# Setup and first-tile schedule of the GNN stage: node-feature weight split, first layernorm transpose and first product regrouped, with constants and helpers renamed or derived

A Trainium2 kernel in raw Bass, reviewed for correctness before it was run.

## The reference

~~~python
import numpy as np
import jax
import jax.numpy as jnp
def _softmax(x, axis=-1):
    return jax.nn.softmax(x, axis=axis)
def _gelu(x):
    return jax.nn.gelu(x, approximate=True)
def _silu(x):
    return jax.nn.silu(x)
def _sigmoid(x):
    return jax.nn.sigmoid(x)
def _layernorm(x, axis=-1, eps=1e-05):
    m = jnp.mean(x, axis=axis, keepdims=True)
    v = jnp.var(x, axis=axis, keepdims=True)
    return (x - m) / jnp.sqrt(v + eps)
def _scatter_add(tgt, idx, src, axis=0):
    return tgt.at[idx].add(src)
def _segment_sum(src, seg, n):
    return jax.ops.segment_sum(src, seg, n)
kernel_name = 'mk_gnn_ffn_d1_gnn_r8_6e35b1'
def setup_inputs(seed: int=0):
    np.random.seed(seed)
    _w = jnp.asarray
    def _rec_inputs():
        import jax
        import jax.numpy as jnp
        _gk = jax.random.key(seed)
        x = -0.0003019 + 1 * jax.random.normal(jax.random.fold_in(_gk, 1), (1250, 1024), jnp.float32)
        src = jax.random.randint(jax.random.fold_in(_gk, 2), (20000,), 0, 1250, jnp.int32)
        dst = jnp.minimum((1250 * jax.random.uniform(jax.random.fold_in(_gk, 3), (20000,)) ** 2.0).astype(jnp.int32), 9999)
        _o = jnp.argsort(dst, stable=True)
        src = src[_o]
        dst = dst[_o]
        return (x, src, dst)
    x, src, dst = _rec_inputs()
    def _L0_gnn_setup():
        import jax, jax.numpy as jnp
        import numpy as np
        N = 2500
        E = 40000
        D_IN = 1024
        D_OUT = 1024
        key = jax.random.key(seed)
        k1, k2, k3, k4 = jax.random.split(key, 4)
        x = jax.random.normal(k1, (N, D_IN), dtype=jnp.float32)
        edge_index = jax.random.randint(k2, (2, E), 0, N, dtype=jnp.int64)
        W = jax.random.normal(k3, (D_OUT, D_IN), dtype=jnp.float32) * (1.0 / np.sqrt(D_IN))
        b = jax.random.normal(k4, (D_OUT,), dtype=jnp.float32) * 0.01
        return {'x': x, 'edge_index': edge_index, 'W': W, 'b': b}
    _L0_gnn_all = _L0_gnn_setup()
    _L0_gnn_in = {k: v for k, v in _L0_gnn_all.items() if k in ('W', 'b')}
    del _L0_gnn_all
    def _L0_ffn_setup():
        import jax, jax.numpy as jnp
        import numpy as np
        EPS = 1e-05
        def _quantize(W):
            gamma = jnp.mean(jnp.abs(W))
            return jnp.clip(jnp.round(W / (gamma + EPS)), -1.0, 1.0)
        key = jax.random.key(seed)
        k_x, k_w1, k_b1, k_w2, k_b2 = jax.random.split(key, 5)
        n_embd = 1024
        d_ff = 4 * n_embd
        B, S = (4, 512)
        bound1 = 1.0 / np.sqrt(n_embd)
        bound2 = 1.0 / np.sqrt(d_ff)
        x = jax.random.normal(k_x, (B, S, n_embd), dtype=jnp.float32)
        W1 = jax.random.uniform(k_w1, (d_ff, n_embd), jnp.float32, -bound1, bound1)
        b1 = jax.random.uniform(k_b1, (d_ff,), jnp.float32, -bound1, bound1)
        W2 = jax.random.uniform(k_w2, (n_embd, d_ff), jnp.float32, -bound2, bound2)
        b2 = jax.random.uniform(k_b2, (n_embd,), jnp.float32, -bound2, bound2)
        return {'x': x, 'W1': W1, 'b1': b1, 'W2': W2, 'b2': b2}
    _L0_ffn_all = _L0_ffn_setup()
    _L0_ffn_in = {k: v for k, v in _L0_ffn_all.items() if k in ('W1', 'b1', 'W2', 'b2')}
    del _L0_ffn_all
    return {'x': x, 'src': src, 'dst': dst, 'L0_gnn_W': _L0_gnn_in['W'], 'L0_gnn_b': _L0_gnn_in['b'], 'L0_ffn_W1': _L0_ffn_in['W1'], 'L0_ffn_b1': _L0_ffn_in['b1'], 'L0_ffn_W2': _L0_ffn_in['W2'], 'L0_ffn_b2': _L0_ffn_in['b2']}
def reference(x, src, dst, L0_gnn_W, L0_gnn_b, L0_ffn_W1, L0_ffn_b1, L0_ffn_W2, L0_ffn_b2):
    import jax
    import jax.numpy as jnp
    def _L0_gnn_ref(x, edge_index, W, b):
        import jax, jax.numpy as jnp
        import numpy as np
        N = 2500
        E = 40000
        D_IN = 1024
        D_OUT = 1024
        num_nodes = x.shape[0]
        self_idx = jnp.arange(num_nodes, dtype=edge_index.dtype)
        ei = jnp.concatenate([edge_index, jnp.stack([self_idx, self_idx], axis=0)], axis=1)
        row, col = (ei[0], ei[1])
        h = jnp.einsum('nd,od->no', x, W) + b
        deg = jnp.zeros((num_nodes,), dtype=h.dtype).at[row].add(1.0)
        deg_inv_sqrt = deg ** (-0.5)
        norm = deg_inv_sqrt[row] * deg_inv_sqrt[col]
        msg = norm[:, None] * h[col]
        out = jax.ops.segment_sum(msg, row, num_segments=num_nodes)
        return out
    def _L0_ffn_ref(x, W1, b1, W2, b2):
        import jax, jax.numpy as jnp
        import numpy as np
        EPS = 1e-05
        def _quantize(W):
            gamma = jnp.mean(jnp.abs(W))
            return jnp.clip(jnp.round(W / (gamma + EPS)), -1.0, 1.0)
        Wq1 = _quantize(W1)
        Wq2 = _quantize(W2)
        h = jax.nn.relu(jnp.einsum('bsd,fd->bsf', x, Wq1) + b1)
        out = jnp.einsum('bsf,df->bsd', h, Wq2) + b2
        return out
    edge_index = jnp.stack([src, dst])
    x = x + _L0_gnn_ref(_layernorm(x, axis=-1), edge_index, L0_gnn_W, L0_gnn_b)
    x = x + _L0_ffn_ref(_layernorm(x, axis=-1)[None], L0_ffn_W1, L0_ffn_b1, L0_ffn_W2, L0_ffn_b2)[0]
    return x
_drawn_inputs = setup_inputs
def setup_inputs(seed=0):
    import zlib
    import numpy as np
    out = dict(_drawn_inputs(seed))
    spreads = {}
    factors = {'L0_gnn_b': 7.337, 'L0_ffn_b1': 64.0, 'L0_ffn_b2': 64.0}
    for name, (base, spread) in spreads.items():
        noise = np.random.default_rng([zlib.crc32(name.encode()), seed]).standard_normal(out[name].shape)
        drawn = base * np.exp(spread * noise) if base else spread * noise
        out[name] = jnp.asarray(drawn.astype(out[name].dtype))
    for name, factor in factors.items():
        out[name] = (out[name] * factor).astype(out[name].dtype)
    return out
~~~

## The kernel before

This version passed the check below.

Parts that the change does not touch are left out, as marked.

~~~python
from contextlib import ExitStack
import concourse.bass as bass
from concourse import mybir
F32 = mybir.dt.float32
F16 = mybir.dt.float16
BF16 = mybir.dt.bfloat16
F8 = mybir.dt.float8e4
I32 = mybir.dt.int32
ALU = mybir.AluOpType
ACT = mybir.ActivationFunctionType
AX = mybir.AxisListType
P = 128
NODES = 1250
EDGES = 20000
D = 1024
F = 4096
TILE = 125
NT = NODES // TILE
ET = EDGES // TILE
GROUP = 4
EG = ET // GROUP
KD = D // P
KF = F // P
HALF = D // 2
EPS = 1e-5
LNS = float(2 ** 10)
TOP = float(2 ** 14)
EXACT16 = 2048
DIGIT = 256.0
DIGIT_MAX = 127
EXPONENT = 0x7F800000
ROUND = 12582912.0
THIRD = 417
THIRDS = 3
COLS = THIRD * THIRDS
SLOT_S, SLOT_D = THIRD + 1, TILE + 1
SLOTS = 4 * GROUP
MAX_STEPS = EG // 2
FIELD_BITS = 7
FIELD = 2 ** FIELD_BITS
SHIFT = NT * MAX_STEPS + 2 * NT
BLOCKS = ((0, 500), (500, 500), (1000, 250))
WCH = D
NCH = D * F // (P * WCH)
WG_LOADS = 4
WG_K = KD // WG_LOADS
AMID, AFTER = range(2), range(2, KD)
WG_TURN = 3
WG_BEFORE = 6
RAW = 3
LOW = 32
HIGH = -(-NODES // LOW)
DEG_TILES = 32
DEG_CHUNKS = ET // DEG_TILES
A_WG = 2 * KD * NODES
A_SIZE = A_WG + 2 * KD * D
A_SRC = 4 * KD * TILE
A_DST = A_SRC + (SLOTS + 1) * SLOT_S
A_DIGITS = A_DST + SLOTS * SLOT_D + SLOTS % 2
B_H = 0
B_C = 2 * NT * D
B_CLO = B_C + NT * COLS
B_IOTA = B_CLO + NT * COLS // 2 + 1
B_IDX = B_IOTA + THIRD + 1
B_IOTA_DST = B_IDX + 2 * 4 * (ET + NT)
B_REST = B_IOTA_DST + TILE * GROUP
B_W2 = 0
B_HID = KF * D // 2
B_SIZE = B_HID + KF * 2 * BLOCKS[0][1]
TURN_BANK, H_BANK, C_BANK, SUM_BANK = 0, 2, 4, 7
AGG_BANKS = (4, 2)
UP_BANKS = (6, 7, 2, 3)
DOWN_BANKS = (4, 0)
def gnn_ffn(nc, x, src_t, dst_t, dst_g, wg_t, bg, w1_t, b1, w2_t, b2, out):
    ctx = ExitStack()
    with ctx:
        def sb(name, shape, dt):
            return ctx.enter_context(nc.sbuf_tensor(name, shape, dt))
        def sem(name):
            return ctx.enter_context(nc.semaphore(name))
# ... lines 81 to 94 left out
        ps = ctx.enter_context(nc.psum_tensor("ps", [P, 8, 512], F32))
        x1b = nc.dram_tensor("x1b", (NODES, D), F32).ap()
        degrees = nc.dram_tensor("degrees", (HIGH * LOW, 1), F32).ap()
# ... lines 98 to 132 left out
        tile_start = area_b[:, b_run + 8 * (NT + 1):b_run + 8 * (NT + 1) + 2 * NT].bitcast(F32)
        idx_i = ev[:, 0, 0:2 * ET].bitcast(I32)
        idx_g = ev[:, 0, 2 * ET:2 * ET + EDGES // EG].bitcast(I32)
        src_f = ev[:, 1, ET:2 * ET + NT]
        w2q = area_b[:, B_W2:B_HID].bitcast(F8).rearrange("p (f n) -> p f n", f=KF)
        hid = area_b[:, B_HID:B_SIZE].rearrange("p (f s n) -> p f s n", f=KF, s=2)
        entry = sb("entry", [P, NT + 1], F32)
        def col(a, n=1):
            return small[:, a:a + n]
        edge_max, edge_min = col(0), col(1)
        rel_a, rel_b = col(2, NT), col(12, NT)
        votes, voted = col(22, 2 * NT), col(42, 2 * NT)
        deg, dinv = col(62, NT), col(72, NT)
        h_scale, out_scale = rel_a, rel_b
        peak, peak_all = col(82), col(83)
        deg_max = col(1)
        sumsq, root, bound, back = col(84, 3), col(87, 3), col(90, 3), col(93, 3)
        stats = sb("stats", [P, 2, 12], F32)
        mean_var = sb("mean_var", [P, 2, 2], F32)
        std = sb("std", [P, 2], F32)
        rstd = sb("rstd", [P, 2], F32)
        eps = sb("eps", [P, 1], F32)
        part = sb("part", [P, 4], F32)
        wg_sq = sb("wg_sq", [P, WG_LOADS], F32)
        scal = sb("scal", [P, 16], F32)
        s_w = scal[:, 0:1]
        s_hq = scal[:, 1:2]
        s_hid = scal[:, 2:3]
        i_w, i_hq, i_hid = scal[:, 3:4], scal[:, 4:5], scal[:, 5:6]
        s_psum_h = scal[:, 6:7]
        s_psum_hid = scal[:, 7:8]
        thr = scal[:, 8:10]
        edges_in, bg_in, b1_in, b2_in = sem("edges_in"), sem("bg_in"), sem("b1_in"), sem("b2_in")
        wg_in = [sem(f"wg_in{s}") for s in range(WG_LOADS)]
        x_in = [sem("x_in0"), sem("x_in1")]
        raw_in = [sem(f"raw_in{r}") for r in range(RAW + 3)]
        iota_done, pcol_done, votes_in, votes_done = sem("iota_done"), sem("pcol_done"), sem("votes_in"), sem("votes_done")
        consts_done, table_done = sem("consts_done"), sem("table_done")
        squares_done, squares_in, squares_sum = sem("squares_done"), sem("squares_in"), sem("squares_sum")
        sumsq_done, root_done, scales_done = sem("sumsq_done"), sem("root_done"), sem("scales_done")
        eps_set, deg_stored, deg_in = sem("eps_set"), sem("deg_stored"), sem("deg_in")
        wg_hi_done, wg_done = sem("wg_hi_done"), sem("wg_done")
        hot_done, hot_used = sem("hot_done"), sem("hot_used")
        deg_done, deg_root, peak_in, peak_done, degrees_done = (
# ... lines 177 to 216 left out
        SUMS = [7] * 6 + [6] * 3 + [4]
        QUANTS = [3] * 8 + [2, 1]
        EARLY = sum(QUANTS)
# ... lines 220 to 232 left out
        def chunk_src(n):
            w, m = n // NCH, n % NCH
            if w:
                return w2_t[m * P:(m + 1) * P, :]
            q, k = m // KD, m % KD
            return w1_t[k * P:(k + 1) * P, q * WCH:(q + 1) * WCH]
        def wait_chunk(eng, kind, n):
            at = place[kind, n]
            eng.wait_ge(raw_in[slot_of[at]], 16 * slot_use[at])
            return stages[slot_of[at]]
        def quantised(n):
            w, m = n // NCH, n % NCH
            if w:
                return w2q[:, m, :]
            q, k = m // KD, m % KD
            return w1q[:, k, q * WCH:(q + 1) * WCH]
        def BESIDE(f):
            return min(EARLY + 1 + -(-f * (2 * NCH - EARLY) // KF), 2 * NCH)
        block = ctx.enter_context(nc.Block())
        def store_out(sp, i):
            sp.wait_ge(out_done, i + 3)
            sp.dma_start(out[i * TILE:(i + 1) * TILE, :], ev[0:TILE, i % 2, :]).then_inc(stored[i % 2], 16)
        @block.sync
        def _(sp):
            sent = [0]
            def load_chunk():
# ... lines 259 to 266 left out
            def load_x(k):
# ... lines 268 to 272 left out
                sp.dma_start(xt[0:TILE, k % 2, :], x[t * TILE:(t + 1) * TILE, :]).then_inc(x_in[k % 2], 16)
            sp.dma_start(idx_i[0:TILE, 0:ET], src_t).then_inc(edges_in, 16)
            sp.dma_start(idx_i[0:TILE, ET:2 * ET], dst_t).then_inc(edges_in, 16)
            sp.dma_start(idx_g[0:EG, :], dst_g).then_inc(edges_in, 16)
            for s in range(WG_LOADS):
# ... lines 278 to 285 left out
            sp.wait_ge(deg_done, 1)
            sp.dma_start(degrees.rearrange("(p n) o -> p (n o)", n=LOW), deg_rows[:, :]).then_inc(deg_stored, 16)
            sp.wait_ge(deg_stored, 16)
            sp.dma_start(deg[0:TILE, :].unsqueeze(2), degrees[0:NODES, :].rearrange("(t p) o -> p t o", p=TILE),
                         allow_slow_non_contiguous=True).then_inc(deg_in, 16)
            for t in range(NT):
                if t == 0:
                    load_x(2)
                for n in range(SUMS[t]):
                    if n == 3 and t < NT - 1:
                        load_x(t + 3)
                    load_chunk()
            sp.wait_ge(h_out, NT)
            sp.dma_start(brow[:, :], b2.partition_broadcast(P)).then_inc(b2_in, 16)
            for i in range(NT):
# ... lines 301 to 321 left out
        def _(pool):
            nc.gpsimd.iota(tile_start[:, :], pattern=[[TILE, NT]], base=0, channel_multiplier=0,
                           allow_small_or_imprecise_dtypes=True).then_inc(pcol_done, 1)
            nc.gpsimd.iota(pcol[:, :], pattern=[[1, 1]], base=0, channel_multiplier=1,
                           allow_small_or_imprecise_dtypes=True).then_inc(pcol_done, 1)
            nc.gpsimd.iota(iota[:, :], pattern=[[1, THIRD]], base=0, channel_multiplier=0,
                           allow_small_or_imprecise_dtypes=True).then_inc(iota_done, 1)
            nc.gpsimd.iota(iota_dst[:, :, :], pattern=[[1, TILE], [0, GROUP]], base=0, channel_multiplier=0,
                           allow_small_or_imprecise_dtypes=True)
            nc.gpsimd.iota(iota_rep[:, :, :], pattern=[[1, HIGH], [0, DEG_TILES]], base=0, channel_multiplier=0,
                           allow_small_or_imprecise_dtypes=True).then_inc(iota_done, 1)
            pool.wait_ge(votes_in, 1)
            nc.gpsimd.partition_all_reduce(voted, votes, P, bass.bass_isa.ReduceOp.max).then_inc(votes_done, 1)
            pool.wait_ge(peak_in, 1)
            nc.gpsimd.partition_all_reduce(peak_all, peak, P, bass.bass_isa.ReduceOp.max).then_inc(peak_done, 1)
            def ln_low(k):
                pool.wait_ge(turned_hi, k + 1)
                nc.gpsimd.tensor_tensor(
                    norm(k, 1), xn[:, k % 2, 0:KD * TILE].rearrange("p (b n) -> p b n", b=KD),
                    norm(k, 0), ALU.subtract).then_inc(ln_done, 1)
            def h_parts(t):
                pool.wait_ge(h_scaled, t + 1)
                nc.gpsimd.tensor_copy(h[0:TILE, 0, t, :], ev[0:TILE, t % 2, :]).then_inc(h_hi, 1)
                pool.wait_ge(h_hi, t + 1)
                nc.gpsimd.tensor_tensor(h[0:TILE, 1, t, :], ev[0:TILE, t % 2, :], h[0:TILE, 0, t, :],
                                        ALU.subtract).then_inc(h_ready, 1)
            for k in range(KD):
                pool.wait_ge(wg_hi_done, k + 1)
                nc.gpsimd.tensor_tensor(wg[:, 1, k, :], wg_raw[:, k, :], wg[:, 0, k, :],
                                        ALU.subtract).then_inc(wg_done, 1)
                if k == WG_TURN:
                    ln_low(0)
            pool.wait_ge(degrees_done, 1)
            largest = load_peak(pool)
            for t in range(NT):
                if 1 <= t < NT - 1:
                    h_parts(t - 1)
                with pool.If(largest <= DIGIT_MAX):
                    pool.wait_ge(c_split, t + 1)
                    nc.gpsimd.tensor_tensor(digits[0:TILE, t % 2, 1, :], digits[0:TILE, t % 2, 1, :],
                                            ct[0:TILE, t, THIRD:2 * THIRD], ALU.subtract).then_inc(c_low, 1)
                if t + 1 < NT:
                    ln_low(t + 1)
            h_parts(NT - 2)
            h_parts(NT - 1)
            pool.wait_ge(b2_in, 16)
            for i in range(NT):
                if i == NT - 1:
                    ln_low(NT + i - 1)
                pool.wait_ge(xn_done, NT + i + 1)
                nc.gpsimd.tensor_tensor(ev[0:TILE, i % 2, :], ev[0:TILE, i % 2, :], brow[0:TILE, :],
                                        ALU.add).then_inc(x1b_done, 1)
                pool.wait_ge(x1b_done, i + 1)
                pool.dma_start(x1b[i * TILE:(i + 1) * TILE, :], ev[0:TILE, i % 2, :]).then_inc(x1b_stored[i % 2], 16)
                if 1 <= i < NT - 1:
                    ln_low(NT + i - 1)
            ln_low(2 * NT - 1)
        @block.scalar
        def _(act):
            def ln_std(k):
                act.wait_ge(var_done, k + 1)
                nc.scalar.activation(std[0:TILE, k % 2:k % 2 + 1], mean_var[0:TILE, k % 2, 1:2], ACT.Sqrt,
                                     scale=LNS ** -2, bias=eps[0:TILE, :]).then_inc(std_done, 1)
            def ln_hi(k):
                act.wait_ge(turned, k + 1)
                turned_ps = ps[:, TURN_BANK:TURN_BANK + 2, 0:4 * TILE]
                nc.scalar.activation(xn[:, k % 2, 0:KD * TILE].rearrange("p (a n) -> p a n", a=2), turned_ps, ACT.Copy)
                if k == NT:
                    act.wait_ge(h_done, NT)
                nc.scalar.activation(norm(k, 0).rearrange("p (a b) n -> p a b n", a=2),
                                     turned_ps.rearrange("p a (b n) -> p a b n", b=4),
# ... lines 393 to 395 left out
            for s in range(WG_LOADS):
                act.wait_ge(wg_in[s], 16)
                nc.scalar.activation(wg_junk[:, s * WG_K * D:(s + 1) * WG_K * D],
                                     wg_raw[:, s * WG_K:(s + 1) * WG_K, :].rearrange("p k n -> p (k n)"),
                                     ACT.Square, accum_out=wg_sq[:, s:s + 1]).then_inc(squares_done, 1)
            act.wait_ge(b1_in, 16)
            nc.scalar.activation(wg_junk[:, KD * D:KD * D + KF], b1s[:, :], ACT.Square,
                                 accum_out=part[:, 2:3]).then_inc(squares_done, 1)
            act.wait_ge(bg_in, 16)
            nc.scalar.activation(wg_junk[:, KD * D + KF:KD * D + KF + D], brow[:, :], ACT.Square,
                                 accum_out=part[:, 3:4]).then_inc(squares_done, 1)
            act.wait_ge(sumsq_done, 1)
            nc.scalar.activation(root, sumsq, ACT.Sqrt).then_inc(root_done, 1)
            ln_std(0)
            act.wait_ge(scales_done, 1)
            for k in range(KD):
                if k == WG_TURN:
                    ln_hi(0)
                if k == WG_BEFORE:
                    act.wait_ge(deg_in, 16)
                    nc.scalar.activation(dinv[0:TILE, :], deg[0:TILE, :], ACT.Sqrt).then_inc(deg_root, 1)
                nc.scalar.activation(wg[:, 0, k, :], wg_raw[:, k, :], ACT.Copy, scale=s_w).then_inc(wg_scaled, 1)
                act.wait_ge(wg_scaled, 2 * k + 1)
                nc.scalar.activation(wg_raw[:, k, :], wg_raw[:, k, :], ACT.Copy, scale=s_w).then_inc(wg_scaled, 1)
                act.wait_ge(wg_scaled, 2 * k + 2)
                act.sem_inc(wg_hi_done, 1)
            ln_std(1)
            def sum_chunks(first, number):
                for n in range(first, first + number):
                    chunk = wait_chunk(act, "sum", n)
                    nc.scalar.activation(chunk, chunk, ACT.Abs,
                                         accum_out=wabs[:, n // NCH, n % NCH:n % NCH + 1]).then_inc(w_summed, 1)
            def h_scale_up(t):
                act.wait_ge(h_out, t + 1)
                nc.scalar.activation(ev[0:TILE, t % 2, :], ev[0:TILE, t % 2, :], ACT.Copy,
                                     scale=h_scale[0:TILE, t:t + 1]).then_inc(h_scaled, 1)
# ... lines 432 to 460 left out
            def signs(m):
                w = m // NCH
                if m == 0:
                    act.wait_ge(thr_done, 1)
                    act.wait_ge(h_done, NT)
                if m == NCH:
                    act.wait_ge(thr_done, 2)
# ... lines 468 to 471 left out
            for i in range(NT):
# ... lines 473 to 476 left out
                if i >= 1:
                    ln_hi(NT + i - 1)
            def hid_high(before, f, u, number):
                act.wait_ge(up_done, before + 1)
                act.wait_ge(relu_free, before + 1)
                r = relu_tile(u, number)
                nc.scalar.activation(r, ps[:, UP_BANKS[u], 0:number].unsqueeze(1), ACT.Relu,
                                     scale=s_psum_hid, bias=b1s[:, bass.ds(f, 1)]).then_inc(up_free, 1)
                act.wait_ge(up_free, before + 5)
                nc.scalar.activation(hid[:, bass.ds(f, 1), 0, 0:number], r, ACT.Copy).then_inc(hid_hi, 1)
            for b, (first, number) in enumerate(BLOCKS):
                if b:
                    act.wait_ge(down_done, first // TILE)
                if b == 0:
                    for f in range(KF):
                        while m < min(BESIDE(f + 1), 2 * NCH):
                            signs(m)
                            m += 1
                        if f == 2:
                            ln_hi(2 * NT - 1)
                        if f == 0 or f == 2:
                            act.wait_ge(ln_done, 2 * NT - 1 + f // 2)
                        hid_high(f, f, f % 4, number)
                else:
                    with act.Fori(0, KF // 4) as q:
# ... lines 502 to 504 left out
        def _(dve):
# ... lines 506 to 545 left out
            def ln_apply(k):
# ... lines 547 to 549 left out
                if k >= 2:
                    dve.wait_ge(ln_done, k - 1)
                rows = xt[0:TILE, s, :] if k < NT else ev[0:TILE, s, :]
                nc.vector.tensor_scalar(xn[0:TILE, s, :], rows, mean_var[0:TILE, s, 0:1], rstd[0:TILE, s:s + 1],
                                        ALU.subtract, ALU.mult).then_inc(xn_done, 1)
            dve.wait_ge(iota_done, 2)
            nc.vector.tensor_scalar(ident[:, :], iota[:, 0:P], pcol[:, :], None, ALU.is_equal)
            nc.vector.tensor_scalar(ident16[:, :], iota[:, 0:P], pcol[:, :], None,
                                    ALU.is_equal).then_inc(consts_done, 1)
            settle(nc.vector.tensor_scalar(src_value[0:TILE, 0:ET], src_f[0:TILE, 0:ET], 1.0 / LOW, 0.5 / LOW - 0.5,
                                           ALU.mult, ALU.add))
            settle(nc.vector.tensor_scalar(src_hi[0:TILE, :], src_value[0:TILE, 0:ET], ROUND, -ROUND, ALU.add, ALU.add))
            settle(nc.vector.scalar_tensor_tensor(src_lo[0:TILE, :], src_hi[0:TILE, :], -float(LOW),
                                                  src_f[0:TILE, 0:ET], ALU.mult, ALU.add))
            def degree_chunk(c):
                for hots, part_of in ((hot_lo, src_lo), (hot_hi, src_hi)):
                    n = hots.shape[2]
                    last = nc.vector.tensor_tensor(
                        hots[0:TILE, c, :, :], iota_rep[0:TILE, 0:n, :],
                        part_of[0:TILE, c * DEG_TILES:(c + 1) * DEG_TILES].unsqueeze(1).broadcast_to(
                            (TILE, n, DEG_TILES)), ALU.is_equal)
                last.then_inc(hot_done, 1)
            def square_sums():
                dve.wait_ge(squares_done, WG_LOADS + 2)
                nc.vector.tensor_copy(part[:, 1:2], part[:, 2:3])
                nc.vector.tensor_reduce(part[:, 0:1], wg_sq[:, :], AX.X, ALU.add).then_inc(squares_in, 1)
            for c in range(DEG_CHUNKS):
                degree_chunk(c)
# ... lines 578 to 582 left out
            settle(nc.vector.tensor_reduce(deg_max[0:HIGH, :], deg_rows[0:HIGH, :], AX.X, ALU.max))
            nc.vector.tensor_copy(peak[0:HIGH, :], deg_max[0:HIGH, :]).then_inc(peak_in, 1)
            dve.wait_ge(votes_done, 1)
            last_group, first_group = voted[:, 0:NT], voted[:, NT:2 * NT]
# ... lines 587 to 594 left out
            settle(nc.vector.tensor_scalar(rel_b, steps_all, 0.5, 0.25, ALU.mult, ALU.add))
            nc.vector.memset(run[:, :, :, :], 0.0)
            settle(nc.vector.tensor_scalar(rel_b, rel_b, ROUND, -ROUND, ALU.add, ALU.add))
            nc.vector.tensor_copy(run[:, 0, 0, 1:NT + 1], rel_b)
            settle(nc.vector.tensor_tensor(run[:, 0, 1, 1:NT + 1], steps_all, rel_b, ALU.subtract))
            a, shift = 0, 1
            while shift <= NT:
                nc.vector.tensor_copy(run[:, 1 - a, :, 0:shift], run[:, a, :, 0:shift])
                settle(nc.vector.tensor_tensor(run[:, 1 - a, :, shift:NT + 1], run[:, a, :, shift:NT + 1],
                                               run[:, a, :, 0:NT + 1 - shift], ALU.add))
                a, shift = 1 - a, 2 * shift
            settle(nc.vector.tensor_scalar(first_group, first_group, float(SHIFT), None, ALU.add))
            nc.vector.memset(entry[:, NT:NT + 1], 0.0)
            settle(nc.vector.scalar_tensor_tensor(entry[:, 0:NT], run[:, a, 0, 0:NT], -2.0, first_group,
                                                  ALU.mult, ALU.add))
            settle(nc.vector.scalar_tensor_tensor(entry[:, :], entry[:, :], float(FIELD), run[:, a, 0, :], ALU.mult, ALU.add))
            nc.vector.scalar_tensor_tensor(small_i[:, 0:NT + 1], entry[:, :], float(FIELD), run[:, a, 1, :],
                                           ALU.mult, ALU.add).then_inc(table_done, 1)
            settle(nc.vector.tensor_scalar(src_third[0:TILE, :], src_f[0:TILE, :], float(THIRD), None, ALU.is_ge))
            settle(nc.vector.tensor_scalar(src_col[0:TILE, :], src_f[0:TILE, :], 2.0 * THIRD, None, ALU.is_ge))
            nc.vector.tensor_scalar(src_value[0:TILE, :], src_third[0:TILE, :], 1.0 - 1.0 / DIGIT, 1.0 / DIGIT,
                                    ALU.mult, ALU.add)
            settle(nc.vector.tensor_tensor(src_third[0:TILE, :], src_third[0:TILE, :], src_col[0:TILE, :], ALU.add))
            settle(nc.vector.scalar_tensor_tensor(src_value[0:TILE, :], src_col[0:TILE, :], DIGIT - 1.0,
                                                  src_value[0:TILE, :], ALU.mult, ALU.add))
            settle(nc.vector.scalar_tensor_tensor(src_col[0:TILE, :], src_third[0:TILE, :], -float(THIRD),
                                                  src_f[0:TILE, :], ALU.mult, ALU.add))
            square_sums()
            ln_stats(0)
            dve.wait_ge(squares_sum, 1)
            nc.vector.tensor_copy(sumsq[:, 0:2], ps[:, H_BANK + 1, 0:2])
            nc.vector.tensor_copy(sumsq[:, 2:3], part[:, 3:4]).then_inc(sumsq_done, 1)
            dve.wait_ge(root_done, 1)
            settle(nc.vector.scalar_tensor_tensor(root[:, 2:3], root[:, 0:1], D ** 0.5, root[:, 2:3],
# ... lines 629 to 646 left out
            def weight_sum(w):
                dve.wait_ge(w_summed, NCH * (w + 1))
                nc.vector.tensor_reduce(part[:, w:w + 1], wabs[:, w, :], AX.X, ALU.add).then_inc(w_sum_in, 1)
            def threshold(w):
                dve.wait_ge(w_sum, w + 1)
# ... lines 652 to 654 left out
            def h_leave(t):
                dve.wait_ge(h_done, t + 1)
                if t == 0:
                    dve.wait_ge(bg_in, 16)
                if t >= 2:
                    dve.wait_ge(h_ready, t - 1)
                for b in range(2):
                    last = nc.vector.scalar_tensor_tensor(
                        ev[0:TILE, t % 2, b * HALF:(b + 1) * HALF], ps[0:TILE, H_BANK + b, :], s_psum_h[0:TILE, :],
                        brow[0:TILE, b * HALF:(b + 1) * HALF], ALU.mult, ALU.add)
                last.then_inc(h_out, 1)
            def one_hots(base, start, end, s, waited):
                with dve.Fori(start, end) as step:
# ... lines 668 to 689 left out
            for t in range(NT):
                if t:
                    dve.drain().then_inc(moved, 1)
                    dve.wait_ge(moved, 2 * t)
                nc.vector.tensor_scalar(dst_rel[0:TILE, :], dst_16[0:TILE, :], -float(t * TILE), None,
                                        ALU.add).then_inc(moved, 1)
                dve.wait_ge(moved, 2 * t + 1)
# ... lines 697 to 699 left out
                        one_hots(base[s], before[s], end[s], s, 0)
                with dve.If(largest > DIGIT_MAX):
                    for r in range(THIRDS):
                        n = THIRDS * t + r
                        dve.drain().then_inc(masked, 1)
                        dve.wait_ge(masked, 2 * n + 1)
                        nc.vector.tensor_scalar(src_value[0:TILE, :], src_third[0:TILE, :], float(r), None,
                                                ALU.is_equal).then_inc(masked, 1)
                        dve.wait_ge(masked, 2 * n + 2)
                        self_hot(THIRDS * t + r)
                        for s in range(2):
                            one_hots(base[s], before[s], end[s], s, passes_before(before[s], end[s], r))
                if t == 0:
                    dve.wait_ge(deg_root, 1)
                    settle(nc.vector.reciprocal(dinv[0:TILE, :], dinv[0:TILE, :]))
                    nc.vector.tensor_scalar(h_scale[0:TILE, :], dinv[0:TILE, :], s_hq[0:TILE, :], None, ALU.mult)
                    settle(nc.vector.tensor_scalar(out_scale[0:TILE, :], dinv[0:TILE, :], i_hq[0:TILE, :], None, ALU.mult))
                    ln_stats(1)
                    ln_apply(1)
# ... lines 719 to 752 left out
            def quantise(m):
                w, chunk = m // NCH, stages[slot_of[place["quant", m]]]
                dve.wait_ge(w_sign, m + 1)
                nc.vector.scalar_tensor_tensor(quantised(m), chunk, thr[:, w:w + 1], quantised(m),
                                               ALU.is_gt, ALU.min, saturate=False).then_inc(w_quant, 1)
            m = 0
            for i in range(NT):
# ... lines 760 to 776 left out
                if i == 1:
                    threshold(1)
            def hid_low(before, f, u, number):
                dve.wait_ge(hid_hi, before + 1)
                nc.vector.tensor_tensor(hid[:, bass.ds(f, 1), 1, 0:number], relu_tile(u, number),
                                        hid[:, bass.ds(f, 1), 0, 0:number], ALU.subtract).then_inc(relu_free, 1)
            for b, (first, number) in enumerate(BLOCKS):
                if b == 0:
                    for f in range(KF):
                        while m < BESIDE(f):
                            quantise(m)
                            m += 1
                        hid_low(f, f, f % 4, number)
                    while m < 2 * NCH:
                        quantise(m)
                        m += 1
                else:
                    with dve.Fori(0, KF // 4) as q:
                        for u in range(4):
# ... lines 796 to 809 left out
        def _(pe):
# ... lines 811 to 816 left out
            pe.wait_ge(consts_done, 1)
            for c in range(ET):
                chunk, n = c // DEG_TILES, c % DEG_TILES
                if n == 0:
                    pe.wait_ge(hot_done, chunk + 1)
                last = nc.tensor.matmul(ps[0:HIGH, SUM_BANK, 0:LOW], hot_hi[0:TILE, chunk, :, n],
                                        hot_lo[0:TILE, chunk, :, n], start=(c == 0), stop=(c == ET - 1))
                if c % DEG_TILES == DEG_TILES - 1:
                    last.then_inc(hot_used, 1)
                if c == ET - 1:
                    pe.wait_ge(squares_in, 1)
                    nc.tensor.matmul(ps[:, H_BANK + 1, 0:2], ones[:, :], part[:, 0:2], start=True,
                                     stop=True).then_inc(squares_sum, 1)
            def turn(k):
                pe.wait_ge(xn_done, k + 1)
                if k >= 1:
                    pe.wait_ge(turned_hi, k)
                for b in range(KD):
                    last = nc.tensor.transpose(ps[:, TURN_BANK + b // 4, (b % 4) * TILE:(b % 4 + 1) * TILE],
                                               xn[0:TILE, k % 2, b * P:(b + 1) * P], ident[0:TILE, 0:TILE])
                last.then_inc(turned, 1)
            turn(0)
            pe.wait_ge(table_done, 1)
            def first_product(t, ks=range(KD)):
                if ks[0] == 0:
                    pe.wait_ge(ln_done, t + 1)
                    if t >= 1:
                        pe.wait_ge(h_out, t)
                for k in ks:
                    if t == 0:
                        pe.wait_ge(wg_done, k + 1)
                    for s, v in ((0, 0), (0, 1), (1, 0)):
                        for c in range(2):
                            last = nc.tensor.matmul(ps[0:TILE, H_BANK + c, :], ln_r[:, t % 2, s, k, :],
                                                    wg[:, v, k, c * HALF:(c + 1) * HALF],
                                                    start=(k == 0 and s == 0 and v == 0),
                                                    stop=(k == KD - 1 and s == 1))
                if ks[-1] == KD - 1:
                    last.then_inc(h_done, 1)
            before = [0, 0]
            _, end = load_tile(pe, 1)
            pe.wait_ge(degrees_done, 1)
            largest = load_peak(pe)
            def self_counts(n, bank):
                pe.wait_ge(self_done, n + 1)
                nc.tensor.matmul(ps[0:TILE, bank, 0:THIRD], ident16[0:TILE, 0:TILE], one_self[0:TILE, :],
                                 start=True, stop=False, skip_group_check=True).then_inc(self_used, 1)
            def edge_counts(start, end, s, waited, bank):
                with pe.Fori(start, end) as step:
                    for v in range(2):
                        pe.wait_ge(hot[s][v], waited + step + 1)
                        for g in range(GROUP):
                            slot = (2 * s + v) * GROUP + g
                            last = nc.tensor.matmul(ps[0:TILE, bank, 0:THIRD], one_dst[0:TILE, 2 * s + v, :, g],
                                                    one_src[0:TILE, slot, :], start=False, stop=False,
                                                    skip_group_check=True)
                        last.then_inc(hot_free[s][v], 1)
            for t in range(NT):
                with pe.If(largest <= DIGIT_MAX):
                    if t >= 3:
                        pe.wait_ge(c_out, t - 2)
                    self_counts(t, C_BANK + t % 3)
                    for s in range(2):
                        edge_counts(before[s], end[s], s, 0, C_BANK + t % 3)
                        if t == s == 0:
                            first_product(0, AMID)
                with pe.If(largest > DIGIT_MAX):
                    if t >= 1:
                        pe.wait_ge(c_hi, t)
                        pe.wait_ge(c_out, t)
                    for r in range(THIRDS):
                        self_counts(THIRDS * t + r, C_BANK + r)
                        for s in range(2):
                            edge_counts(before[s], end[s], s, passes_before(before[s], end[s], r), C_BANK + r)
                    if t == 0:
                        first_product(0, AMID)
                pe.drain().then_inc(c_done, 1)
                if t == 0:
                    first_product(0, AFTER)
                if t + 1 < NT:
                    turn(t + 1)
                if t:
                    first_product(t)
                if t + 1 < NT:
                    before, end = end, load_tile(pe, t + 2)[1]
            def weight_total(w):
                pe.wait_ge(w_sum_in, w + 1)
                nc.tensor.matmul(ps[:, SUM_BANK, w:w + 1], ones[:, :], part[:, w:w + 1], start=True,
                                 stop=True).then_inc(w_sum, 1)
            weight_total(0)
            def aggregate(i, counts, j, start, stop):
# ... lines 908 to 930 left out
            aggregate_tiles(0, range(NT - 1))
            pe.wait_ge(h_out, NT)
            aggregate_tiles(1, range(NT - 1))
            pe.wait_ge(h_ready, NT)
# ... lines 935 to 944 left out
            for b, (first, number) in enumerate(BLOCKS):
                if b == 0:
                    pe.wait_ge(ln_done, NT + number // TILE)
                if b == 1:
                    pe.wait_ge(ln_done, 2 * NT)
                for f in range(KF):
                    pe.wait_ge(up_free, b * KF + f + 1)
# ... lines 952 to 955 left out
                    if b == 0 and f % (WCH // P) == 0:
                        pe.wait_ge(w_quant, KD * (f * P // WCH + 1))
                    for k in range(KD):
                        for s in range(2):
# ... lines 960 to 963 left out
                if b == 0:
                    pe.wait_ge(w_quant, 2 * NCH - 4)
                tiles = range(first // TILE, (first + number) // TILE)
                for i in tiles:
# ... lines 968 to 970 left out
                    for f in range(KF):
                        if i == tiles[0] and f == KF - 4:
                            pe.wait_ge(relu_free, 4 + KF * (b + 1))
                            if b == 0:
                                pe.wait_ge(w_quant, 2 * NCH)
                        for s in range(2):
                            for c in range(2):
# ... lines 978 to 983 left out
_INS = ["x", "src_t", "dst_t", "dst_g", "wg_t", "bg", "w1_t", "b1", "w2_t", "b2"]
def kernel(x, src, dst, L0_gnn_W, L0_gnn_b, L0_ffn_W1, L0_ffn_b1, L0_ffn_W2, L0_ffn_b2):
# ... lines 986 to 1002 left out
    args = [nc.dram_tensor(n, arrays[n].shape, mybir.dt.from_np(arrays[n].dtype), kind="ExternalInput").ap()
            for n in _INS]
    out = nc.dram_tensor("out", (NODES, D), F32, kind="ExternalOutput").ap()
# ... lines 1006 to 1009 left out
~~~

## The change

The change simplifies the start of the GNN stage. Each engine now finishes all eight slices of the weight split before it handles the first transposed layernorm tile, and the tensor engine runs the first product of tile 0 in one piece after that tile's edge counts instead of in two pieces. `THIRD` is derived rather than written out, an unused scalar view is dropped, `BESIDE` becomes `quantised_by`, and repeated expressions get names. The arithmetic and the layout of memory stay the same.

~~~diff
--- before.py
+++ after.py
@@ -29,24 +29,22 @@
 DIGIT = 256.0
 DIGIT_MAX = 127
 EXPONENT = 0x7F800000
 ROUND = 12582912.0
-THIRD = 417
 THIRDS = 3
+THIRD = -(-NODES // THIRDS)
 COLS = THIRD * THIRDS
 SLOT_S, SLOT_D = THIRD + 1, TILE + 1
 SLOTS = 4 * GROUP
 MAX_STEPS = EG // 2
 FIELD_BITS = 7
 FIELD = 2 ** FIELD_BITS
-SHIFT = NT * MAX_STEPS + 2 * NT
+SHIFT = NT * (MAX_STEPS + 2)
 BLOCKS = ((0, 500), (500, 500), (1000, 250))
 WCH = D
 NCH = D * F // (P * WCH)
 WG_LOADS = 4
 WG_K = KD // WG_LOADS
-AMID, AFTER = range(2), range(2, KD)
-WG_TURN = 3
 WG_BEFORE = 6
 RAW = 3
 LOW = 32
 HIGH = -(-NODES // LOW)
@@ -144,9 +142,9 @@
         votes, voted = col(22, 2 * NT), col(42, 2 * NT)
         deg, dinv = col(62, NT), col(72, NT)
         h_scale, out_scale = rel_a, rel_b
         peak, peak_all = col(82), col(83)
-        deg_max = col(1)
+        deg_max = edge_min
         sumsq, root, bound, back = col(84, 3), col(87, 3), col(90, 3), col(93, 3)
         stats = sb("stats", [P, 2, 12], F32)
         mean_var = sb("mean_var", [P, 2, 2], F32)
         std = sb("std", [P, 2], F32)
@@ -157,9 +155,9 @@
         scal = sb("scal", [P, 16], F32)
         s_w = scal[:, 0:1]
         s_hq = scal[:, 1:2]
         s_hid = scal[:, 2:3]
-        i_w, i_hq, i_hid = scal[:, 3:4], scal[:, 4:5], scal[:, 5:6]
+        i_hq, i_hid = scal[:, 4:5], scal[:, 5:6]
         s_psum_h = scal[:, 6:7]
         s_psum_hid = scal[:, 7:8]
         thr = scal[:, 8:10]
         edges_in, bg_in, b1_in, b2_in = sem("edges_in"), sem("bg_in"), sem("b1_in"), sem("b2_in")
@@ -245,9 +243,9 @@
             if w:
                 return w2q[:, m, :]
             q, k = m // KD, m % KD
             return w1q[:, k, q * WCH:(q + 1) * WCH]
-        def BESIDE(f):
+        def quantised_by(f):
             return min(EARLY + 1 + -(-f * (2 * NCH - EARLY) // KF), 2 * NCH)
         block = ctx.enter_context(nc.Block())
         def store_out(sp, i):
             sp.wait_ge(out_done, i + 3)
@@ -333,8 +331,12 @@
             pool.wait_ge(votes_in, 1)
             nc.gpsimd.partition_all_reduce(voted, votes, P, bass.bass_isa.ReduceOp.max).then_inc(votes_done, 1)
             pool.wait_ge(peak_in, 1)
             nc.gpsimd.partition_all_reduce(peak_all, peak, P, bass.bass_isa.ReduceOp.max).then_inc(peak_done, 1)
+            for k in range(KD):
+                pool.wait_ge(wg_hi_done, k + 1)
+                nc.gpsimd.tensor_tensor(wg[:, 1, k, :], wg_raw[:, k, :], wg[:, 0, k, :],
+                                        ALU.subtract).then_inc(wg_done, 1)
             def ln_low(k):
                 pool.wait_ge(turned_hi, k + 1)
                 nc.gpsimd.tensor_tensor(
                     norm(k, 1), xn[:, k % 2, 0:KD * TILE].rearrange("p (b n) -> p b n", b=KD),
@@ -344,14 +346,9 @@
                 nc.gpsimd.tensor_copy(h[0:TILE, 0, t, :], ev[0:TILE, t % 2, :]).then_inc(h_hi, 1)
                 pool.wait_ge(h_hi, t + 1)
                 nc.gpsimd.tensor_tensor(h[0:TILE, 1, t, :], ev[0:TILE, t % 2, :], h[0:TILE, 0, t, :],
                                         ALU.subtract).then_inc(h_ready, 1)
-            for k in range(KD):
-                pool.wait_ge(wg_hi_done, k + 1)
-                nc.gpsimd.tensor_tensor(wg[:, 1, k, :], wg_raw[:, k, :], wg[:, 0, k, :],
-                                        ALU.subtract).then_inc(wg_done, 1)
-                if k == WG_TURN:
-                    ln_low(0)
+            ln_low(0)
             pool.wait_ge(degrees_done, 1)
             largest = load_peak(pool)
             for t in range(NT):
                 if 1 <= t < NT - 1:
@@ -408,18 +405,17 @@
             nc.scalar.activation(root, sumsq, ACT.Sqrt).then_inc(root_done, 1)
             ln_std(0)
             act.wait_ge(scales_done, 1)
             for k in range(KD):
-                if k == WG_TURN:
-                    ln_hi(0)
                 if k == WG_BEFORE:
                     act.wait_ge(deg_in, 16)
                     nc.scalar.activation(dinv[0:TILE, :], deg[0:TILE, :], ACT.Sqrt).then_inc(deg_root, 1)
                 nc.scalar.activation(wg[:, 0, k, :], wg_raw[:, k, :], ACT.Copy, scale=s_w).then_inc(wg_scaled, 1)
                 act.wait_ge(wg_scaled, 2 * k + 1)
                 nc.scalar.activation(wg_raw[:, k, :], wg_raw[:, k, :], ACT.Copy, scale=s_w).then_inc(wg_scaled, 1)
                 act.wait_ge(wg_scaled, 2 * k + 2)
                 act.sem_inc(wg_hi_done, 1)
+            ln_hi(0)
             ln_std(1)
             def sum_chunks(first, number):
                 for n in range(first, first + number):
                     chunk = wait_chunk(act, "sum", n)
@@ -488,9 +484,9 @@
                 if b:
                     act.wait_ge(down_done, first // TILE)
                 if b == 0:
                     for f in range(KF):
-                        while m < min(BESIDE(f + 1), 2 * NCH):
+                        while m < min(quantised_by(f + 1), 2 * NCH):
                             signs(m)
                             m += 1
                         if f == 2:
                             ln_hi(2 * NT - 1)
@@ -555,11 +551,12 @@
             dve.wait_ge(iota_done, 2)
             nc.vector.tensor_scalar(ident[:, :], iota[:, 0:P], pcol[:, :], None, ALU.is_equal)
             nc.vector.tensor_scalar(ident16[:, :], iota[:, 0:P], pcol[:, :], None,
                                     ALU.is_equal).then_inc(consts_done, 1)
-            settle(nc.vector.tensor_scalar(src_value[0:TILE, 0:ET], src_f[0:TILE, 0:ET], 1.0 / LOW, 0.5 / LOW - 0.5,
+            in_lows = src_value[0:TILE, 0:ET]
+            settle(nc.vector.tensor_scalar(in_lows, src_f[0:TILE, 0:ET], 1.0 / LOW, 0.5 / LOW - 0.5,
                                            ALU.mult, ALU.add))
-            settle(nc.vector.tensor_scalar(src_hi[0:TILE, :], src_value[0:TILE, 0:ET], ROUND, -ROUND, ALU.add, ALU.add))
+            settle(nc.vector.tensor_scalar(src_hi[0:TILE, :], in_lows, ROUND, -ROUND, ALU.add, ALU.add))
             settle(nc.vector.scalar_tensor_tensor(src_lo[0:TILE, :], src_hi[0:TILE, :], -float(LOW),
                                                   src_f[0:TILE, 0:ET], ALU.mult, ALU.add))
             def degree_chunk(c):
                 for hots, part_of in ((hot_lo, src_lo), (hot_hi, src_hi)):
@@ -606,9 +603,10 @@
             settle(nc.vector.tensor_scalar(first_group, first_group, float(SHIFT), None, ALU.add))
             nc.vector.memset(entry[:, NT:NT + 1], 0.0)
             settle(nc.vector.scalar_tensor_tensor(entry[:, 0:NT], run[:, a, 0, 0:NT], -2.0, first_group,
                                                   ALU.mult, ALU.add))
-            settle(nc.vector.scalar_tensor_tensor(entry[:, :], entry[:, :], float(FIELD), run[:, a, 0, :], ALU.mult, ALU.add))
+            settle(nc.vector.scalar_tensor_tensor(entry[:, :], entry[:, :], float(FIELD), run[:, a, 0, :],
+                                                  ALU.mult, ALU.add))
             nc.vector.scalar_tensor_tensor(small_i[:, 0:NT + 1], entry[:, :], float(FIELD), run[:, a, 1, :],
                                            ALU.mult, ALU.add).then_inc(table_done, 1)
             settle(nc.vector.tensor_scalar(src_third[0:TILE, :], src_f[0:TILE, :], float(THIRD), None, ALU.is_ge))
             settle(nc.vector.tensor_scalar(src_col[0:TILE, :], src_f[0:TILE, :], 2.0 * THIRD, None, ALU.is_ge))
@@ -705,9 +703,9 @@
                         dve.wait_ge(masked, 2 * n + 1)
                         nc.vector.tensor_scalar(src_value[0:TILE, :], src_third[0:TILE, :], float(r), None,
                                                 ALU.is_equal).then_inc(masked, 1)
                         dve.wait_ge(masked, 2 * n + 2)
-                        self_hot(THIRDS * t + r)
+                        self_hot(n)
                         for s in range(2):
                             one_hots(base[s], before[s], end[s], s, passes_before(before[s], end[s], r))
                 if t == 0:
                     dve.wait_ge(deg_root, 1)
@@ -782,9 +780,9 @@
                                         hid[:, bass.ds(f, 1), 0, 0:number], ALU.subtract).then_inc(relu_free, 1)
             for b, (first, number) in enumerate(BLOCKS):
                 if b == 0:
                     for f in range(KF):
-                        while m < BESIDE(f):
+                        while m < quantised_by(f):
                             quantise(m)
                             m += 1
                         hid_low(f, f, f % 4, number)
                     while m < 2 * NCH:
@@ -822,12 +820,11 @@
                 last = nc.tensor.matmul(ps[0:HIGH, SUM_BANK, 0:LOW], hot_hi[0:TILE, chunk, :, n],
                                         hot_lo[0:TILE, chunk, :, n], start=(c == 0), stop=(c == ET - 1))
                 if c % DEG_TILES == DEG_TILES - 1:
                     last.then_inc(hot_used, 1)
-                if c == ET - 1:
-                    pe.wait_ge(squares_in, 1)
-                    nc.tensor.matmul(ps[:, H_BANK + 1, 0:2], ones[:, :], part[:, 0:2], start=True,
-                                     stop=True).then_inc(squares_sum, 1)
+            pe.wait_ge(squares_in, 1)
+            nc.tensor.matmul(ps[:, H_BANK + 1, 0:2], ones[:, :], part[:, 0:2], start=True,
+                             stop=True).then_inc(squares_sum, 1)
             def turn(k):
                 pe.wait_ge(xn_done, k + 1)
                 if k >= 1:
                     pe.wait_ge(turned_hi, k)
@@ -836,24 +833,21 @@
                                                xn[0:TILE, k % 2, b * P:(b + 1) * P], ident[0:TILE, 0:TILE])
                 last.then_inc(turned, 1)
             turn(0)
             pe.wait_ge(table_done, 1)
-            def first_product(t, ks=range(KD)):
-                if ks[0] == 0:
-                    pe.wait_ge(ln_done, t + 1)
-                    if t >= 1:
-                        pe.wait_ge(h_out, t)
-                for k in ks:
+            def first_product(t):
+                pe.wait_ge(ln_done, t + 1)
+                if t >= 1:
+                    pe.wait_ge(h_out, t)
+                for k in range(KD):
                     if t == 0:
                         pe.wait_ge(wg_done, k + 1)
                     for s, v in ((0, 0), (0, 1), (1, 0)):
                         for c in range(2):
                             last = nc.tensor.matmul(ps[0:TILE, H_BANK + c, :], ln_r[:, t % 2, s, k, :],
                                                     wg[:, v, k, c * HALF:(c + 1) * HALF],
-                                                    start=(k == 0 and s == 0 and v == 0),
-                                                    stop=(k == KD - 1 and s == 1))
-                if ks[-1] == KD - 1:
-                    last.then_inc(h_done, 1)
+                                                    start=(k == 0 and s == 0 and v == 0), stop=(k == KD - 1 and s == 1))
+                last.then_inc(h_done, 1)
             before = [0, 0]
             _, end = load_tile(pe, 1)
             pe.wait_ge(degrees_done, 1)
             largest = load_peak(pe)
@@ -877,23 +871,19 @@
                         pe.wait_ge(c_out, t - 2)
                     self_counts(t, C_BANK + t % 3)
                     for s in range(2):
                         edge_counts(before[s], end[s], s, 0, C_BANK + t % 3)
-                        if t == s == 0:
-                            first_product(0, AMID)
                 with pe.If(largest > DIGIT_MAX):
                     if t >= 1:
                         pe.wait_ge(c_hi, t)
                         pe.wait_ge(c_out, t)
                     for r in range(THIRDS):
                         self_counts(THIRDS * t + r, C_BANK + r)
                         for s in range(2):
                             edge_counts(before[s], end[s], s, passes_before(before[s], end[s], r), C_BANK + r)
-                    if t == 0:
-                        first_product(0, AMID)
                 pe.drain().then_inc(c_done, 1)
                 if t == 0:
-                    first_product(0, AFTER)
+                    first_product(0)
                 if t + 1 < NT:
                     turn(t + 1)
                 if t:
                     first_product(t)
~~~

## The check

The check is the build for the chip, then a run in the instruction-level simulator with its race detector on. The run must end, and the outputs must be finite and agree with the reference within bounds. The ways it can end:

A. it passes
B. a data race: two accesses to the same memory (SBUF, PSUM or DRAM) that nothing orders, a PSUM bank conflict among them
C. a semaphore race: a wait that different increments can meet, or an increment or clear that is not ordered with a wait and can change what the wait sees
D. deadlock or hang: instructions wait on each other for ever, whether the build finds the cycle, the simulator stops, or the run times out
E. NaN or inf turns up in an output or on the way
F. wrong values: finite, but they differ from the reference by more than the check allows
G. a read of memory that was never written or still holds another tile's data, or an access out of bounds
H. the build refuses the kernel: no space, an operand or instruction that the hardware rules do not allow, or a check of the builder such as low-precision accumulation
I. the chip stops the program with an error

## The review, before the run

**Constants and names.** `THIRD = -(-NODES // THIRDS)` gives 417, the old literal, so `COLS` stays 1251 and all `A_*` and `B_*` offsets stand. `SHIFT` is 10·(20+2) = 220, as 10·20+20 was. `deg_max = edge_min` is still `col(1)`. `self_hot(n)` follows `n = THIRDS * t + r`, and `in_lows` is the same slice. Both shown uses of `BESIDE` are renamed. `i_w` disappears, but columns 3:4 of `scal` keep their place. A use of `i_w` in the unshown scale code would be a NameError at build, a small residual risk.

**Deadlock.** Scalar now runs eight weight slices, then `ln_hi(0)`, then `ln_std(1)`.
- At `k == WG_BEFORE` it waits for `deg_in`. That comes from sync after `deg_done` and the degree round trip, none of which needs `turned_hi` or `ln_done`.
- `ln_hi(0)` needs `turned` 1. The tensor engine issues `turn(0)` before it waits for `table_done` or any edge count.
- `ln_std(1)` needs `var_done` 2. Vector gives it after `deg_root`, which scalar raises at k = 6, ahead of `ln_hi(0)`.
- Pool needs `wg_hi_done` 1..8, then `turned_hi` 1. Scalar supplies them in exactly that order.
- The tensor engine's tile 0 edge counts need only vector's one-hots. `first_product(0)` then waits for `ln_done` 1 and `wg_done` 1..8. No cycle appears.

**Semaphore counts.** Each moved semaphore has one incrementing engine. `wg_scaled` still reaches 2k+1 and 2k+2 inside slice k, and `wg_done` still ends at 8. `ln_done` still counts 1 for tile 0. `h_done` gets one increment per tile, now without the `ks[-1]` test. `squares_sum` gets one increment after the degree loop, where it sat in the last trip before.

**Buffers of the first layernorm tile.** Scalar overwrites `xn[:, 0]` only after `turned` 1, and pool reads it after `turned_hi` 1. Vector's `ln_apply(2)` waits for `ln_done` 1. `norm(2)` overwrites half 0 of `ln_r` only after `turned` 3, and `turn(2)` follows `first_product(0)` in tensor order. `turn(1)` still waits for `turned_hi` 1.

**PSUM.** The squares matmul uses bank 3, and vector copies it before `sumsq_done`. That leads through `root_done` and `scales_done` to `wg_hi_done` and `wg_done`, so `first_product(0)` cannot reach bank 3 early. Tile 0 counts use banks 4 to 6 and products use 2 and 3. By the Trainium skill's PSUM page, a starting matmul clears written-bits only in its own bank, so joining the two halves disturbs no open group. The k, s, v order of accumulation is unchanged, and so are the sums.

**Place that deserves the least trust.** `c_done` for tile 0 used to come after `first_product(0, AMID)`, which had seen `ln_done` 1 and `wg_done` 2. It now comes before any product. If the unshown layout laid `wg_raw` under the first count tile `ct`, the count evacuation could overwrite slice 0 while pool still subtracts it.

The sizes suggest otherwise, though the declaration is not shown. `wg_raw` needs 16384 two-byte elements, and the 20480-element `h` region would hold it. Writers of `h` are pool's `h_parts`, which follow the whole weight loop in pool order and also wait for `h_scaled`. That chain runs through `h_done`, hence all eight `wg_done`. `digits` at 13122 (3344 elements) ends at 16466, below `A_WG` at 20000.

The opposite dependency is that `wg_done` 8 no longer implies `ln_done` 1. The shown consumers of tile 0's layernorm wait for `ln_done` or `turned_hi` explicitly.

**Uninitialised reads and numerics.** No moved instruction reads earlier than before, no operand or dtype changes, and every sum keeps its order.

Chances: A 90, B 4, C 1, D 1.5, E 0.3, F 0.7, G 0.5, H 1.8, I 0.2.

Forecast: A

## The result

The version passed the check.

## Why

The change moves instructions past waits, so the question is which orders those waits carried and what carries them now. The version before also passed. The run after the change shows that no race, hang or wrong value was found.

**Scalar slices 3 to 7.** In the old order `ln_hi(0)` stood at k = 3, so slices 3 to 7 ran only after `turned` reached 1, behind `turn(0)` and the whole degree loop. They now run without that wait.

What still holds them behind the degree loop is `act.wait_ge(scales_done, 1)`. Vector waits at `dve.wait_ge(squares_sum, 1)` before it computes the scales; the line that raises `scales_done` is not printed. The tensor engine issues that matmul after the last degree matmul. Moved out of the loop, it sits at the same point in the stream, because `c == ET - 1` was true only in the last trip.

**No cycle around `deg_root`.** In scalar's code the holder comes first: `.then_inc(deg_root, 1)` at `k == WG_BEFORE`. The waiter `ln_std(1)` comes after the loop and needs `var_done` 2. Vector waits at `dve.wait_ge(deg_root, 1)` and calls `ln_stats(1)` after it.

Had `ln_std(1)` been put before the loop, scalar would wait for vector and vector for a `deg_root` that scalar had not reached. That variant was not run.

**First layernorm tile.** `turn(0)` stands before `pe.wait_ge(table_done, 1)`, so scalar's `act.wait_ge(turned, k + 1)` can be met. Pool's `ln_low(0)` waits for `turned_hi` 1. `first_product` keeps `pe.wait_ge(ln_done, t + 1)`.

That last wait matters. Before, `ln_low(0)` ran after slice 3, so in pool order `wg_done` 8 came after it. Now `wg_done` 8 comes before it. A slip that dropped the `ln_done` wait and relied on `wg_done` would let the matmuls read `norm(0, 1)` too early. That slip was not run.

**Tile 0 counts.** `c_done` is now raised before any product, so the reader of the counts no longer inherits `wg_done` 2 and `ln_done` 1. The counts of tile 0 use bank 4 on the small-degree path, or banks 4 to 6 on the other; the product uses banks 2 and 3. A starting matmul in one group therefore does not touch the other group's bank.

In SBUF, the shape of `digits` is not printed; taken as two slots of two rows of 418 fp32 values and counted in two-byte elements, it ends at 13122 + 2·2·2·418 = 16466, below `A_WG` = 20000. The race detector reported nothing on the rest.

**Bank 3 reuse.** The sums of squares are copied before `sumsq_done`. The chain `root_done`, `scales_done`, `wg_hi_done`, `wg_done` then stands before `first_product(0)`.

**Numbers.** `THIRD` is 417 and `SHIFT` is 220, as before. The product keeps its k, s, v order and its start flag, so its sums are built the same way.

**Not settled.** The placement of `wg_raw` and `ct` in memory is not declared in the printed code, so that they are disjoint, or their accesses ordered, rests on the pass. Only one side of the `DIGIT_MAX` test is taken for a given peak, and the result does not say which. About 16 edges per source node suggests the small-degree side, which would leave the other side not run.

## On a chip

Nothing shown ran on a chip. The Trainium skill's GPSIMD reference says that consecutive Pool instructions do not synchronise its cores; the moved Pool subtractions work within each partition and wait on semaphores for their inputs, so by the code nothing new is exposed there. How the coarser schedule affects time is not measured.

## The review in hindsight

The forecast was right. The deciding steps were the chain from `deg_in` through `deg_root` to `ln_std(1)`, and the remark that `c_done` for tile 0 now comes before any product and so no longer implies progress on the weight split.

There is one real gap. The review lists two lost implications, the early `c_done` and `wg_done` 8 no longer implying `ln_done` 1, but not a third. Scalar's slices 3 to 7 and the `deg_root` activation no longer run behind `turned` 1.

Under "Uninitialised reads and numerics" it says "No moved instruction reads earlier than before", which holds for `ln_hi(0)`, `ln_low(0)` and the product but not for the weight slices that used to follow the first two. Those scalar instructions may now start before `turn(0)` has finished.

The shown code closes the point for the degree loop, provided that the unprinted raise of `scales_done` follows vector's scale code. `scales_done` then depends on `squares_sum`, which the tensor engine issues after that loop. The review used the same chain, but only for bank 3.

Its doubt about `wg_raw` under `ct` was reasonable, and it said that the declaration was not shown.

## What to carry to other kernels

When a regrouping moves a block later on one engine, list the instructions that used to follow it and now run before it: they have lost every order which the block's wait gave them. For each, find another semaphore chain that still covers the buffers and banks it touches. When one wait used to imply another through an engine's program order, check that each consumer waits explicitly for what it reads or is still covered by another semaphore chain. Before joining or splitting a matmul group, confirm which banks other open groups hold, since a starting matmul clears the written-bits of its whole bank in the quadrants it writes.
